# A change to a kernel

A Trainium2 kernel in raw Bass. Each change is traced through the code before it is run; then its result is given, and at the end why.

## The inputs

The reference program's inputs, by name, type and shape:

~~~text
L0_attn_x: float32 [4, 1024, 128]
L0_attn_weight_q: float32 [128, 128]
L0_attn_weight_k: float32 [128, 128]
L0_attn_weight_v: float32 [128, 128]
L0_attn_theta: float32 [128]
L0_ffn_w1_w: float32 [512, 128]
L0_ffn_w1_s: float32 [512]
L0_ffn_w2_w: float32 [512, 128]
L0_ffn_w2_s: float32 [512]
L0_ffn_h1_w: float32 [512, 512]
L0_ffn_h1_s: float32 [512]
L0_ffn_h2_w: float32 [512, 512]
L0_ffn_h2_s: float32 [512]
L0_ffn_w3_w: float32 [128, 512]
L0_ffn_w3_s: float32 [128]
L1_attn_W_in: float32 [128, 256]
L1_attn_b_in: float32 [256]
L1_attn_conv_w: float32 [128, 4]
L1_attn_conv_b: float32 [128]
L1_attn_W_x: float32 [128, 32]
L1_attn_b_x: float32 [32]
L1_attn_A_log: float32 [128, 16]
L1_attn_D_param: float32 [128]
L1_attn_W_out: float32 [128, 128]
L1_attn_b_out: float32 [128]
L1_ffn_w_router: float32 [128]
L1_ffn_W1: float32 [128, 512]
L1_ffn_b1: float32 [512]
L1_ffn_W2: float32 [512, 128]
L1_ffn_b2: float32 [128]
~~~

## The kernel

This version passes the check below. Parts that the changes do not touch are left out, as marked.

~~~python
from contextlib import ExitStack
import numpy as np
import concourse.bass as bass
from concourse import mybir
F32 = mybir.dt.float32
F32R = mybir.dt.float32r
BF16 = mybir.dt.bfloat16
I32 = mybir.dt.int32
ALU = mybir.AluOpType
ACT = mybir.ActivationFunctionType
P = 128
BATCH = 4
SEQ = 1024
HALF = 512
CH = SEQ // P
CPH = HALF // P
HID = 512
KT = HID // P
NSTATE = 16
DPG = P // NSTATE
NGRP = P // DPG
TAPS = 4
CREDIT = 1
MEM_STEPS = CH - 3
TOPK = SEQ // 2
MOD_UP, MOD_DOWN = (0, 9), (6, 12)
GAMMA = 0.96875
EPS = 1e-5
COLS = {}
_at = 0
for _name, _n in [("w1_s", KT), ("w2_s", KT), ("h1_s", KT), ("h2_s", KT), ("w3_s", 1), ("theta", 1),
                  ("b_in", 2), ("conv_w", TAPS), ("conv_b", 1), ("D", 1), ("b_out", 1), ("b1", KT),
                  ("b2", 1), ("b_x", 2), ("A_log", NGRP), ("gamma_col", 1)]:
    COLS[_name] = slice(_at, _at + _n)
    _at += _n
NCOLS = _at
L0_ACT = ([("xnT", g) for g in range(2)] + [("q", g) for g in range(2)]
          + [("z1", 0, 0), ("z1", 0, 1), ("z1", 0, 2), ("u", 0), ("z1", 0, 3), ("u", 1)]
          + [("h1", 0, m) for m in range(KT)] + [("h2", 0, m) for m in range(KT)]
          + [("z1", 1, m) for m in range(KT)] + [("w3", 0)]
          + [("h1", 1, m) for m in range(KT)] + [("h2", 1, m) for m in range(KT)] + [("w3", 1)]
          + [("tok", g) for g in range(2)])
L0_DVE = ([(k, g) for g in range(2) for k in ("scores", "outer")]
          + [("z2", g, m) for g in range(2) for m in range(KT)] + [("s", g) for g in range(2)])
L1_ACT = ([(k, g) for k in ("xnT", "ssm", "score", "gate", "B", "C") for g in range(2)]
          + [("ffn", g, m) for g in range(2) for m in range(KT)])
L1_DVE = [(k, g) for k in ("score_col", "rank") for g in range(2)]
for _gr in range(NGRP):
    L1_DVE += [("xs", _gr, g) for g in range(2)]
    if _gr in MOD_DOWN:
        L1_DVE.append(("ffn", MOD_DOWN.index(_gr)))
L1_DVE += [("out", g) for g in range(2)]
HIDDEN = [(k, g, m) for g, k in ((0, "z"), (0, "h1"), (0, "h2"), (1, "z"), (1, "h1"), (1, "h2")) for m in range(KT)]
HIDDEN_IN_SLOT = [[] for _ in range(NGRP)]
for _k, _g, _slot in (("h2", 0, 1), ("z", 1, 3), ("h1", 1, 7), ("h2", 1, 10)):
    for _m in range(KT):
        HIDDEN_IN_SLOT[_slot + _m // 2].append((_k, _g, _m))
NSPLIT = NGRP - 1
NPLAIN = 3
def after(b, order, job):
    return b * len(order) + (order.index(job) + 1 + CREDIT)
def program(nc, x_tok, x_feat, small, w_in0, h_w, w3T, retention_w, l1_w, w2_l1, decay_mask, gamma_row,
            identity, before_mask, spread, gather, out):
    with ExitStack() as ctx:
        def sb(name, shape, dt=F32):
            return ctx.enter_context(nc.sbuf_tensor(name, shape, dt))
        def ps(name, shape, dt=F32):
            return ctx.enter_context(nc.psum_tensor(name, shape, dt))
        def sem(name):
            return ctx.enter_context(nc.semaphore(name))
# ... lines 71 to 83 left out
        tri = sb("tri", [P, P])
        spr = sb("spr", [P, NGRP // 2, P], F32R)
        gat = sb("gat", [P, 2 * P - DPG], F32R)
        ones = sb("ones", [P, P], BF16)
# ... lines 88 to 91 left out
        qk = sb("qk", [P, P])
        decay = sb("decay", [P, NGRP])
        inexact = sb("inexact", [P, 4])
        inexact_b = sb("inexact_b", [P, 4], BF16)
        inexact_i = sb("inexact_i", [P, 1], I32)
        W_IN, W_B, W_C, W_R, W_OUT, W_1 = (lw[:, 0:2 * P], lw[:, 2 * P:3 * P], lw[:, 3 * P:4 * P],
                                           lw[:, 4 * P:5 * P], lw[:, 5 * P:6 * P], lw[:, 6 * P:])
        xt = sb("xt", [P, CH, P])
# ... lines 100 to 120 left out
        A, B = (hidAh, hidAl), (hidBh, hidBl)
# ... lines 122 to 135 left out
        ynT = sb("ynT", [P, SEQ])
# ... lines 137 to 191 left out
        l1_act_full = sem("l1_act_full")
# ... lines 193 to 223 left out
        NPARAM = 6
        NPARAM_L1 = 5
        hs_ = lambda g: slice(g * HALF, (g + 1) * HALF)
        ck = lambda c: slice(c * P, (c + 1) * P)
        def scale(name, m=0):
            s = COLS[name].start + m
            return col[:, s:s + 1]
# ... lines 231 to 234 left out
        FFN_WEIGHTS = [(raw_w12, w12h[:].rearrange("p a n -> p (a n)"), w12l[:].rearrange("p a n -> p (a n)"))]
# ... lines 236 to 241 left out
        def _(sp):
            def load_x(b):
                sp.wait_ge(l0_dve_full, (b - 1) * len(L0_DVE) + (L0_DVE.index(("outer", 1)) + 1 + CREDIT))
                sp.dma_start(xt[:], x_tok[bass.ds(b, 1)].rearrange("o p c d -> (o p) c d")).then_inc(x_tok_in, 16)
                sp.wait_ge(x1_ready, b * 2 + CREDIT)
                sp.dma_start(xf[:], x_feat[bass.ds(b, 1)].rearrange("o p t -> (o p) t")).then_inc(x_feat_in, 16)
            def store(b):
                for g in range(2):
                    sp.wait_ge(o_ready, b * 2 + (g + 1) + CREDIT)
                    sp.dma_start(out[bass.ds(b, 1), :, hs_(g)].rearrange("o p t -> (o p) t"), res[:, hs_(g)]).then_inc(stored, 16)
# ... lines 252 to 270 left out
        def _(pool):
# ... lines 272 to 275 left out
            def rstd_l0(b):
                pool.wait_ge(aggr0, b + 1 + CREDIT)
                pool.tensor_tensor(ve0[:], mv0[:, :, 1], eps[:], ALU.add).then_inc(eps0, 1)
                pool.wait_ge(eps0, b + 1 + CREDIT)
                pool.tensor_tensor(rstd0[:], ve0[:], half_neg[:], ALU.pow).then_inc(rstd0_ready, 1)
            def rstd_l1(b):
                for g in range(2):
                    c = slice(g * CPH, (g + 1) * CPH)
                    pool.wait_ge(aggr1, b * 2 + (g + 1) + CREDIT)
                    pool.tensor_tensor(ve1[:, c], mv1[:, c, 1], eps[:, c], ALU.add).then_inc(eps1, 1)
                    pool.wait_ge(eps1, b * 2 + (g + 1) + CREDIT)
                    pool.tensor_tensor(rstd1[:, c], ve1[:, c], half_neg[:, c], ALU.pow).then_inc(rstd1_ready, 1)
            def low_xn(b, g):
                pool.wait_ge(l0_act_done, after(b, L0_ACT, ("xnT", g)))
                pool.tensor_tensor(xnTl[:, hs_(g)], xnT[:, hs_(g)], xnTh[:, hs_(g)].bitcast(F32),
                                   ALU.subtract).then_inc(xn_low, 1)
            def scale_q(b, g):
                pool.wait_ge(l0_dve_full, after(b, L0_DVE, ("scores", g)))
                v = lambda t: t[:, hs_(g)].rearrange("p (c i) -> p c i", i=P)
                pool.tensor_tensor(v(qg), v(q), grow[:].rearrange("p (o i) -> p o i", o=1).broadcast_to([P, CPH, P]),
                                   ALU.mult).then_inc(qg_ready, 1)
            def low_hidden(b, kind, g, m):
                k = HIDDEN.index((kind, g, m))
                if kind == "z":
                    pool.wait_ge(z_high, b * 2 * KT + (g * KT + m + 1) + CREDIT)
                else:
                    pool.wait_ge(l0_act_done, after(b, L0_ACT, (kind, g, m)))
                high, low = pair[kind, g]
                pool.tensor_tensor(low[:, m, :], plain[:, k % NPLAIN, :], high[:, m, :].bitcast(F32),
                                   ALU.subtract).then_inc(hidden_low, 1)
            def weigh_states(b, gr):
                if gr == 0:
                    pool.wait_ge(l1_act_done, after(b, L1_ACT, ("C", 1)))
                    pool.wait_ge(y_full, b * 2 + CREDIT)
                pool.wait_ge(states_ready, b * 2 * NGRP + (2 * gr + 2) + CREDIT)
                if gr >= 2:
                    pool.wait_ge(p_low, b * 2 * NSPLIT + 2 * (gr - 1) + CREDIT)
                pool.tensor_tensor(pr[:, gr % 2, :], hs[:, gr % 2, :], Ct[:], ALU.mult).then_inc(p_ready, 1)
            def head(b0, b1):
                if b0 is not None:
                    for g in range(2):
                        scale_q(b0, g)
                    for m in range(KT):
                        low_hidden(b0, "z", 0, m)
                    for m in range(KT):
                        low_hidden(b0, "h1", 0, m)
            def slot(b0, b1, following, k):
                if b0 is not None and k == 15:
                    rstd_l1(b0)
                if b1 is not None:
                    weigh_states(b1, k)
                if b0 is not None:
                    for job in HIDDEN_IN_SLOT[k]:
                        low_hidden(b0, *job)
                if following is not None and k == 8:
                    rstd_l0(following)
            def stage(b0, b1, following):
                head(b0, b1)
                for k in range(NGRP):
                    slot(b0, b1, following, k)
                if following is not None:
                    for g in range(2):
                        low_xn(following, g)
# ... lines 339 to 350 left out
        def _(act):
# ... lines 352 to 362 left out
            for i in (0, 1, 2, 3):
                raw, high, _ = FFN_WEIGHTS[i]
                act.wait_ge(raw_loaded[i], 16)
                act.activation(high, raw, ACT.Copy).then_inc(weight_high, 1)
            def full0(b, job):
                act.wait_ge(l0_act_full, after(b, L0_ACT, job))
                return bank0a[L0_ACT.index(job) % 2]
            def take1(b, job, out_ap, func=ACT.Copy, **kw):
                act.wait_ge(l1_act_full, after(b, L1_ACT, job))
                act.activation(out_ap, bank1a[:], func, **kw).then_inc(l1_act_done, 1)
            def plain_free(eng, b, k):
                if k >= NPLAIN:
                    eng.wait_ge(hidden_low, b * len(HIDDEN) + (k - NPLAIN + 1) + CREDIT)
                else:
                    eng.wait_ge(hidden_low, b * len(HIDDEN) + CREDIT)
            def hidden(b, kind, g, m):
                k = HIDDEN.index((kind, g, m))
                plain_free(act, b, k)
                bank = full0(b, (kind, g, m))
                act.activation(plain[:, k % NPLAIN, :], bank[:], ACT.Gelu, scale=scale(kind + "_s", m))
                act.activation(pair[kind, g][0][:, m, :], bank[:], ACT.Gelu,
                               scale=scale(kind + "_s", m)).then_inc(l0_act_done, 1)
            def z_silu(b, g, m):
                k = HIDDEN.index(("z", g, m))
                plain_free(act, b, k)
                bank = full0(b, ("z1", g, m))
                act.activation(plain[:, k % NPLAIN, :], bank[:], ACT.Silu, scale=scale("w1_s", m)).then_inc(l0_act_done, 1)
            def z_round(b, g, m):
                k = HIDDEN.index(("z", g, m))
                act.wait_ge(l0_dve_done, after(b, L0_DVE, ("z2", g, m)))
                act.activation(pair["z", g][0][:, m, :], plain[:, k % NPLAIN, :], ACT.Copy).then_inc(z_high, 1)
            def gate_l0(b, g):
                bank = full0(b, ("w3", g))
                act.activation(g0[:, hs_(g)], bank[:], ACT.Silu, scale=scale("w3_s")).then_inc(l0_act_done, 1)
            def retention_in(b):
                for g in range(2):
                    bank = full0(b, ("xnT", g))
                    act.activation(xnT[:, hs_(g)], bank[:], ACT.Copy)
                    act.activation(xnTh[:, hs_(g)], bank[:], ACT.Copy).then_inc(l0_act_done, 1)
            def retention_q(b):
                for g in range(2):
                    act.wait_ge(l0_dve_full, b * len(L0_DVE) + CREDIT)
                    bank = full0(b, ("q", g))
                    act.activation(q[:, hs_(g)], bank[:], ACT.Copy).then_inc(l0_act_done, 1)
            def take_u(b, g):
                bank = full0(b, ("u", g))
                act.activation(u[:, hs_(g)], bank[:], ACT.Copy).then_inc(l0_act_done, 1)
            def head(b0, b1):
# ... lines 411 to 417 left out
                    z_round(b0, 0, KT - 1)
                if b1 is not None:
                    act.wait_ge(conv_step, b1 * TAPS + TAPS + CREDIT)
                    act.activation(xc[:], cv[(TAPS - 1) % 2][:], ACT.Silu, bias=scale("conv_b")).then_inc(xc_ready, 1)
                if b1 is not None:
                    for g in range(2):
                        take1(b1, ("gate", g), gate[:, hs_(g)], ACT.Silu, bias=scale("b_in", 1))
                    act.wait_ge(xc_ready, b1 + 1 + CREDIT)
                    for half in range(2):
                        rows = slice(half * P // 2, (half + 1) * P // 2)
                        last = act.activation(xpair[rows, half, :], xc[rows, :], ACT.Copy)
                    last.then_inc(x_high, 1)
                for k in range(2, CH):
                    if b1 is not None and k >= 4:
                        job, to = (("B", Bt), ("C", Ct))[(k - 4) // 2]
                        take1(b1, (job, k % 2), to[:, hs_(k % 2)], ACT.Identity, bias=scale("b_x", (k - 4) // 2))
                    if b0 is not None and k < 2 + KT:
                        hidden(b0, "h1", 0, k - 2)
                if b1 is not None:
                    act.wait_ge(o_ready, b1 * 2 + CREDIT)
                    act.activation(g1[:], srow[:], ACT.Tanh, scale=0.5).then_inc(sig_ready, 1)
                    act.wait_ge(x1_ready, b1 * 2 + (2 + CREDIT))
                    act.wait_ge(stored, b1 * 32 + CREDIT)
                    act.activation(res[:], x1[:], ACT.Copy).then_inc(res_ready, 1)
            def high_states(b, gr):
                act.wait_ge(p_ready, b * NGRP + (gr + 1) + CREDIT)
                for g in range(2):
                    act.wait_ge(y_half, b * 2 * NSPLIT + (max(2 * gr - 1 + g, 0) + CREDIT))
                    act.activation(prh[:, hs_(g)], pr[:, gr % 2, hs_(g)], ACT.Copy).then_inc(p_high, 1)
            def slot(b0, b1, k):
                split_first = b0 is None or not HIDDEN_IN_SLOT[k]
                if b1 is not None and k > 0 and split_first:
                    high_states(b1, k - 1)
                if b1 is not None and k in MOD_UP:
                    g = MOD_UP.index(k)
                    if g == 0:
                        act.wait_ge(l1_dve_full, b1 * len(L1_DVE) + CREDIT)
                    else:
                        act.wait_ge(l1_dve_full, after(b1, L1_DVE, ("ffn", 0)))
                    for m in range(KT):
                        take1(b1, ("ffn", g, m), fh[:, m, :], ACT.Gelu_apprx_tanh, bias=scale("b1", m))
                if b0 is not None:
                    for n, (kind, g, m) in enumerate(HIDDEN_IN_SLOT[k]):
                        if n == 1 and b1 is not None:
                            high_states(b1, k - 1)
                        if kind != "z":
                            hidden(b0, kind, g, m)
                            continue
                        z_silu(b0, g, m)
                        if m > 0:
                            z_round(b0, g, m - 1)
                        if m == KT - 1:
                            z_round(b0, g, m)
                    if k == 5:
                        act.wait_ge(x1_ready, b0 * 2 + CREDIT)
                        gate_l0(b0, 0)
                    elif k == 13:
                        gate_l0(b0, 1)
                if b1 is not None and k == 13:
                    for g in range(2):
                        act.wait_ge(mod_ready, b1 * 2 + (g + 1) + CREDIT)
                        act.activation(g1[:, hs_(g)], g1[:, hs_(g)], ACT.Silu).then_inc(g1_ready, 1)
                if b0 is not None and k == 14:
                    for g in range(2):
                        bank = full0(b0, ("tok", g))
                        act.activation(early[:, hs_(g)], bank[:], ACT.Copy).then_inc(l0_act_done, 1)
            def tail(b0, following):
                if following is not None:
                    retention_in(following)
                if b0 is not None:
                    for g in range(2):
                        act.wait_ge(mod_ready, b0 * 2 + CREDIT)
                        take1(b0, ("xnT", g), ynT[:, hs_(g)])
                if following is not None:
                    retention_q(following)
                if b0 is not None:
                    for g in range(2):
                        act.wait_ge(p_ready, b0 * NGRP + CREDIT)
                        take1(b0, ("ssm", g), ssm[:, TAPS - 1 + g * HALF:TAPS - 1 + (g + 1) * HALF], ACT.Identity,
                              bias=scale("b_in"))
                    for g in range(2):
                        take1(b0, ("score", g), srow[:, hs_(g)])
            def stage(b0, b1, following):
                head(b0, b1)
                for k in range(NGRP):
                    slot(b0, b1, k)
                tail(b0, following)
            retention_in(0)
            retention_q(0)
            act.wait_ge(l1_params, 16 * NPARAM_L1)
            act.activation(gat[:], raw_gat, ACT.Copy)
            act.activation(spr[:].rearrange("p k n -> p (k n)"), raw_spr, ACT.Copy).then_inc(spr_ready, 1)
            act.wait_ge(weight_low, len(FFN_WEIGHTS))
            act.wait_ge(spr_ready, 1)
            stage(0, None, 1)
# ... lines 513 to 517 left out
        def _(pe):
            def open0a(b, job):
                i = L0_ACT.index(job)
                pe.wait_ge(l0_act_done, b * len(L0_ACT) + (max(i - 1, 0) + CREDIT))
                return bank0a[i % 2]
            def open0d(b, job):
                pe.wait_ge(l0_dve_done, b * len(L0_DVE) + (L0_DVE.index(job) + CREDIT))
                return bank0d
            def open1a(b, job):
                pe.wait_ge(l1_act_done, b * len(L1_ACT) + (L1_ACT.index(job) + CREDIT))
                return bank1a
            def open1d(b, job):
                i = L1_DVE.index(job)
                pe.wait_ge(l1_dve_done, b * len(L1_DVE) + (max(i - 1, 0) + CREDIT))
                return bank1d[i % 2]
            def retention_in(b):
                for g in range(2):
                    pe.wait_ge(xn_ready, b * 2 + (g + 1) + CREDIT)
                    bank = open0a(b, ("xnT", g))
                    for c in range(CPH):
                        last = pe.transpose(bank[:, ck(c)], xn[:, g * CPH + c, :], ident[:])
                    last.then_inc(l0_act_full, 1)
            def retention_q(b):
                for g in range(2):
                    bank = open0a(b, ("q", g))
                    pe.wait_ge(l0_act_done, after(b, L0_ACT, ("xnT", g)))
                    pe.matmul(bank[:], qk[:], xnT[:, hs_(g)], start=True, stop=True).then_inc(l0_act_full, 1)
            def scores(b, g):
                bank = open0d(b, ("scores", g))
                pe.wait_ge(l0_act_done, after(b, L0_ACT, ("q", g)))
                for c in range(g * CPH, (g + 1) * CPH):
                    last = pe.matmul(bank[:, ck(c - g * CPH)], xnT[:, ck(c)], q[:, ck(c)], start=True, stop=True)
                last.then_inc(l0_dve_full, 1)
            def outer(b, g):
                pe.wait_ge(xg_ready, b + 1 + CREDIT)
                bank = open0d(b, ("outer", g))
                for c in range(g * CPH, (g + 1) * CPH):
                    last = pe.matmul(bank[:, ck(c - g * CPH)], xg[:, c, :], xn[:, c, :], start=True, stop=True)
                last.then_inc(l0_dve_full, 1)
            def retention_out(b, g):
                bank = open0a(b, ("u", g))
                pe.wait_ge(qg_ready, b * 2 + (g + 1) + CREDIT)
                pe.wait_ge(l0_dve_done, after(b, L0_DVE, ("outer", g)))
                for c in range(g * CPH, (g + 1) * CPH):
                    pe.matmul(bank[:, ck(c - g * CPH)], xn[:, c, :], sc[:, c, :], start=True, stop=False)
                    last = pe.matmul(bank[:, ck(c - g * CPH)], mem[:, c, :], qg[:, ck(c)], start=False, stop=True)
                last.then_inc(l0_act_full, 1)
            def value(b, g):
                bank = open0d(b, ("s", g))
                pe.wait_ge(l0_act_done, after(b, L0_ACT, ("u", g)))
                pe.matmul(bank[:], wv[:], u[:, hs_(g)], start=True, stop=True).then_inc(l0_dve_full, 1)
            def rest(exact):
                def split_product(bank, terms):
                    passes = []
                    for wh, wl, xh, xl in terms:
                        passes += [(wh, xh), (wh, xl)] if exact else [(wh, xh), (wh, xl), (wl, xh)]
                    for n, (w, x) in enumerate(passes):
                        last = pe.matmul(bank[:], w, x, start=(n == 0), stop=(n == len(passes) - 1))
                    return last
                def z1(b, g, m):
                    pe.wait_ge(xn_low, b * 2 + (g + 1) + CREDIT)
                    bank = open0a(b, ("z1", g, m))
                    split_product(bank, [(w12h[:, 0, ck(m)], w12l[:, 0, ck(m)], xnTh[:, hs_(g)],
                                          xnTl[:, hs_(g)])]).then_inc(l0_act_full, 1)
                def z2(b, g, m):
                    pe.wait_ge(xn_low, b * 2 + (g + 1) + CREDIT)
                    bank = open0d(b, ("z2", g, m))
                    split_product(bank, [(w12h[:, 1, ck(m)], w12l[:, 1, ck(m)], xnTh[:, hs_(g)],
                                          xnTl[:, hs_(g)])]).then_inc(l0_dve_full, 1)
                def hidden_ready(b, kind, g):
                    pe.wait_ge(hidden_low, b * len(HIDDEN) + (HIDDEN.index((kind, g, KT - 1)) + 1 + CREDIT))
                def hidden(b, kind, g, m):
                    i = ("h1", "h2").index(kind)
                    source = ("z", "h1")[i]
                    bank = open0a(b, (kind, g, m))
                    hidden_ready(b, source, g)
                    high, low = pair[source, g]
                    split_product(bank, [(hTh[:, i, kt, ck(m)], hTl[:, i, kt, ck(m)], high[:, kt, :], low[:, kt, :])
                                         for kt in range(KT)]).then_inc(l0_act_full, 1)
                def ffn_out(b, g):
                    bank = open0a(b, ("w3", g))
                    hidden_ready(b, "h2", g)
                    high, low = pair["h2", g]
                    split_product(bank, [(w3h[:, kt, :], w3l[:, kt, :], high[:, kt, :], low[:, kt, :])
                                         for kt in range(KT)]).then_inc(l0_act_full, 1)
                def project(b, job, g, w, source=ynT):
                    bank = open1a(b, (job, g))
                    pe.matmul(bank[:], w, source[:, hs_(g)], start=True, stop=True).then_inc(l1_act_full, 1)
                def to_tokens(b):
                    for g in range(2):
                        bank = open0a(b, ("tok", g))
                        pe.wait_ge(x1_ready, b * 2 + (g + 1) + CREDIT)
                        for c in range(CPH):
                            last = pe.transpose(bank[:, ck(c)], x1[:, ck(g * CPH + c)], ident[:])
                        last.then_inc(l0_act_full, 1)
                def norm_to_features(b):
                    for g in range(2):
                        bank = open1a(b, ("xnT", g))
                        pe.wait_ge(yn_ready, b * 2 + (g + 1) + CREDIT)
                        for c in range(CPH):
                            last = pe.transpose(bank[:, ck(c)], yn[:, g * CPH + c, :], ident[:])
                        last.then_inc(l1_act_full, 1)
                def score_column(b, g):
                    bank = open1d(b, ("score_col", g))
                    pe.wait_ge(l1_act_done, after(b, L1_ACT, ("score", g)))
                    for c in range(CPH):
                        last = pe.transpose(bank[:, ck(c)], srow[:, ck(g * CPH + c)], ident[:])
                    last.then_inc(l1_dve_full, 1)
                def rank(b, c, banks):
                    pe.wait_ge(beats_ready, b * CH + (c + 1) + CREDIT)
                    for g in range(2):
                        last = pe.matmul(banks[g][:], ones[:], beats[:, c % 2, hs_(g)],
                                         start=(c == 0), stop=(c == CH - 1))
                        if c == CH - 1:
                            last.then_inc(l1_dve_full, 1)
                    if c < CH - 1:
                        last.then_inc(ranked, 1)
                def mod_up(b, g):
                    for m in range(KT):
                        bank = open1a(b, ("ffn", g, m))
                        pe.matmul(bank[:], W_1[:, ck(m)], ynT[:, hs_(g)], start=True, stop=True).then_inc(l1_act_full, 1)
                def mod_down(b, g):
                    bank = open1d(b, ("ffn", g))
                    pe.wait_ge(l1_act_done, after(b, L1_ACT, ("ffn", g, KT - 1)))
                    for kt in range(KT):
                        last = pe.matmul(bank[:], w2l[:, kt, :], fh[:, kt, :], start=(kt == 0), stop=(kt == KT - 1))
                    last.then_inc(l1_dve_full, 1)
                def spread_x(b, gr):
                    half, k = divmod(gr, NGRP // 2)
                    for g in range(2):
                        bank = open1d(b, ("xs", gr, g))
                        pe.matmul(bank[:], spr[:, k, :], xpair[:, half, hs_(g)], start=True, stop=True).then_inc(l1_dve_full, 1)
                def gather_y(b, gr):
                    if gr == 0:
                        pe.wait_ge(yd_ready, b * 2 + CREDIT)
                    w = gat[:, P - DPG * (gr + 1):2 * P - DPG * (gr + 1)]
                    if gr < NSPLIT:
                        for g in range(2):
                            pe.wait_ge(p_low, b * 2 * NSPLIT + (2 * gr + g + 1) + CREDIT)
                            pe.matmul(ybank[g][:], w, prh[:, hs_(g)], start=(gr == 0), stop=False)
                            pe.matmul(ybank[g][:], w, prl[:, hs_(g)], start=False, stop=False).then_inc(y_half, 1)
                        return
                    pe.wait_ge(p_ready, b * NGRP + (gr + 1) + CREDIT)
                    for g in range(2):
                        pe.matmul(ybank[g][:], w.bitcast(F32), pr[:, gr % 2, hs_(g)], start=False,
                                  stop=True).then_inc(y_full, 1)
                def fill(b0, b1, k):
                    if b1 is not None and k < 2:
                        project(b1, "gate", k, W_IN[:, P:2 * P])
                    if b1 is not None and k >= 4:
                        if k == 4:
                            pe.wait_ge(xc_ready, b1 + 1 + CREDIT)
                        job, w = (("B", W_B), ("C", W_C))[(k - 4) // 2]
                        project(b1, job, k % 2, w, xc)
                    if b0 is not None and 2 <= k < 2 + KT:
                        hidden(b0, "h1", 0, k - 2)
                def head(b0, b1, first=False):
                    for g in range(2):
                        if b0 is not None and not first:
                            scores(b0, g)
                        if b0 is not None:
                            z1(b0, 0, g)
                        if b1 is not None:
                            score_column(b1, g)
                        if b0 is not None and not first:
                            outer(b0, g)
                    if b0 is not None:
                        z2(b0, 0, 0)
                        z1(b0, 0, 2)
                        z2(b0, 0, 1)
                        retention_out(b0, 0)
                        z2(b0, 0, 2)
                        z1(b0, 0, 3)
                        retention_out(b0, 1)
                        z2(b0, 0, 3)
                    if b1 is not None:
                        banks = [open1d(b1, ("rank", g)) for g in range(2)]
                    for c in range(CH):
                        fill(b0, b1, c)
                        if b1 is not None:
                            rank(b1, c, banks)
                    if b1 is not None:
                        pe.wait_ge(x_low, b1 + 1 + CREDIT)
                        spread_x(b1, 0)
                def slot(b0, b1, following, k):
                    if b1 is not None:
                        if k > 1:
                            gather_y(b1, k - 2)
                        if k in MOD_UP:
                            mod_up(b1, MOD_UP.index(k))
                        elif k in MOD_DOWN:
                            mod_down(b1, MOD_DOWN.index(k))
                    if b0 is not None:
                        for kind, g, m in HIDDEN_IN_SLOT[k]:
                            if kind == "z":
                                z1(b0, g, m)
                                z2(b0, g, m)
                            else:
                                hidden(b0, kind, g, m)
                        if k in (5, 13):
                            g = (5, 13).index(k)
                            ffn_out(b0, g)
                            value(b0, g)
                        elif k == 14:
                            to_tokens(b0)
                    if following is not None and k == NGRP - 1:
                        retention_in(following)
                    if b1 is not None:
                        if k < NGRP - 1:
                            spread_x(b1, k + 1)
                def project_out(b, g):
                    bank = open1d(b, ("out", g))
                    pe.wait_ge(yg_ready, b * 2 + (g + 1) + CREDIT)
                    pe.matmul(bank[:], W_OUT, yg[:, hs_(g)], start=True, stop=True).then_inc(l1_dve_full, 1)
                def tail(b0, b1, following):
                    if b0 is not None:
                        norm_to_features(b0)
                    if b1 is not None:
                        gather_y(b1, NGRP - 2)
                        gather_y(b1, NGRP - 1)
                    if following is not None:
                        retention_q(following)
                    for g in range(2):
                        if b0 is not None:
                            pe.wait_ge(l1_act_done, after(b0, L1_ACT, ("xnT", g)))
                            project(b0, "ssm", g, W_IN[:, 0:P])
                        if b1 is not None:
                            project_out(b1, g)
                    if b0 is not None:
                        for g in range(2):
                            project(b0, "score", g, W_R)
                def stage(b0, b1, following, first=False):
                    head(b0, b1, first)
                    for k in range(NGRP):
                        slot(b0, b1, following, k)
                    tail(b0, b1, following)
                stage(0, None, 1, first=True)
                with pe.Fori(0, BATCH - 2) as b:
                    stage(b + 1, b, b + 2)
                stage(BATCH - 1, BATCH - 2, None)
                stage(None, BATCH - 1, None)
            for semaphore in (l0_act_full, l0_dve_full, l1_act_full, l1_dve_full, y_full, y_half, ranked):
                pe.sem_inc(semaphore, CREDIT)
            pe.wait_ge(wk_ready, 1)
            pe.matmul(bank0d[:, 0:P], wq, wk_th, start=True, stop=True).then_inc(qk_full, 1)
            pe.wait_ge(qk_ready, 1)
            retention_in(0)
# ... lines 765 to 770 left out
            pe.wait_ge(inexact_ready, 1)
            pe.matmul(bank1a[:, 0:len(FFN_WEIGHTS)], ones[:], inexact_b[:], start=True, stop=True).then_inc(inexact_full, 1)
            pe.wait_ge(inexact_known, 1)
            has_low = pe.value_load(inexact_i[0:1, 0:1], min_val=0, max_val=P * len(FFN_WEIGHTS))
            with pe.If(has_low):
                rest(exact=False)
            with pe.Else():
                rest(exact=True)
        @block.vector
        def _(dve):
            for semaphore in (stats0, aggr0, xn_ready, xg_ready, l0_dve_done, mem_step, x1_ready, stats1, aggr1,
# ... lines 782 to 784 left out
                dve.sem_inc(semaphore, CREDIT)
            def full0(b, job):
                dve.wait_ge(l0_dve_full, after(b, L0_DVE, job))
            def full1(b, job):
                dve.wait_ge(l1_dve_full, after(b, L1_DVE, job))
                return bank1d[L1_DVE.index(job) % 2]
            def stats_l0(b):
                dve.wait_ge(x_tok_in, b * 16 + 16)
                for c in range(CH):
                    last = dve.bn_stats(st0[:, c, :], xt[:, c, :])
                last.then_inc(stats0, 1)
                dve.wait_ge(stats0, b + 1 + CREDIT)
                dve.memset(wait_carrier[:, 2:3], 0.0)
                for c in range(CH):
                    last = dve.bn_aggr(mv0[:, c, :], st0[:, c, :])
                last.then_inc(aggr0, 1)
# ... lines 801 to 812 left out
            def mask_scores(b, g):
                cs = slice(g * CPH, (g + 1) * CPH)
                full0(b, ("scores", g))
                dve.tensor_tensor(sc[:, cs, :], bank0d[:].rearrange("p (c i) -> p c i", i=P),
                                  mask[:].rearrange("p (o i) -> p o i", o=1).broadcast_to([P, CPH, P]),
                                  ALU.mult).then_inc(l0_dve_done, 1)
            def memory(b, g):
                full0(b, ("outer", g))
                for c in range(g * CPH, (g + 1) * CPH):
# ... lines 822 to 830 left out
                    last.then_inc(mem_step, 1)
            def z_product(b, g, m):
                k = HIDDEN.index(("z", g, m))
                full0(b, ("z2", g, m))
                dve.wait_ge(l0_act_done, after(b, L0_ACT, ("z1", g, m)))
                dve.scalar_tensor_tensor(plain[:, k % NPLAIN, :], bank0d[:], scale("w2_s", m), plain[:, k % NPLAIN, :],
                                         ALU.mult, ALU.mult).then_inc(l0_dve_done, 1)
            def residual_l0(b, g):
                full0(b, ("s", g))
                dve.wait_ge(l0_act_done, after(b, L0_ACT, ("w3", g)))
                dve.wait_ge(res_ready, b + CREDIT)
                dve.tensor_tensor(sg[:, hs_(g)], bank0d[:], g0[:, hs_(g)], ALU.mult).then_inc(l0_dve_done, 1)
                dve.wait_ge(l0_dve_done, after(b, L0_DVE, ("s", g)))
                dve.wait_ge(x_feat_in, b * 16 + 16)
                dve.tensor_tensor(x1[:, hs_(g)], sg[:, hs_(g)], xf[:, hs_(g)], ALU.add).then_inc(x1_ready, 1)
            def stats_l1(b):
                for g in range(2):
                    dve.wait_ge(l0_act_done, after(b, L0_ACT, ("tok", g)))
                    for c in range(g * CPH, (g + 1) * CPH):
                        last = dve.bn_stats(st1[:, c, :], yn[:, c, :])
                    last.then_inc(stats1, 1)
                for g in range(2):
                    dve.wait_ge(stats1, b * 2 + (g + 1) + CREDIT)
                    dve.memset(wait_carrier[:, g:g + 1], 0.0)
                    for c in range(g * CPH, (g + 1) * CPH):
                        last = dve.bn_aggr(mv1[:, c, :], st1[:, c, :])
                    last.then_inc(aggr1, 1)
            def norm_l1(b):
                for g in range(2):
                    dve.wait_ge(rstd1_ready, b * 2 + (g + 1) + CREDIT)
                    dve.wait_ge(aggr1, b * 2 + (g + 1) + CREDIT)
                    for c in range(g * CPH, (g + 1) * CPH):
                        last = dve.tensor_scalar(yn[:, c, :], yn[:, c, :], mv1[:, c, 0:1], rstd1[:, c:c + 1],
                                                 ALU.subtract, ALU.mult)
                    last.then_inc(yn_ready, 1)
            def pad(b):
                dve.wait_ge(p_ready, b * NGRP + CREDIT)
                dve.memset(ssm[:, 0:TAPS - 1], 0.0).then_inc(pad_ready, 1)
            def score_columns(b):
                for g in range(2):
                    bank = full1(b, ("score_col", g))
                    dve.tensor_copy(scol[:, g * CPH:(g + 1) * CPH],
                                    bank[:].rearrange("p (c i) -> p c i", i=P)[:, :, 0]).then_inc(l1_dve_done, 1)
            def convolve(b, k):
                if k == 0:
                    dve.wait_ge(l1_act_done, after(b, L1_ACT, ("ssm", 1)))
                    dve.wait_ge(pad_ready, b + 1 + CREDIT)
                    dve.tensor_scalar(cv[0][:], ssm[:, 0:SEQ], scale("conv_w", 0), None, ALU.mult).then_inc(conv_step, 1)
                else:
                    dve.wait_ge(conv_step, b * TAPS + k + CREDIT)
                    dve.scalar_tensor_tensor(cv[k % 2][:], ssm[:, k:k + SEQ], scale("conv_w", k), cv[(k + 1) % 2][:],
                                             ALU.mult, ALU.add).then_inc(conv_step, 1)
            def low_x(b):
                dve.wait_ge(x_high, b + 1 + CREDIT)
                for half in range(2):
                    rows = slice(half * P // 2, (half + 1) * P // 2)
                    other = slice((1 - half) * P // 2, (2 - half) * P // 2)
                    last = dve.tensor_tensor(xpair[other, half, :], xc[rows, :], xpair[rows, half, :].bitcast(F32),
                                             ALU.subtract)
                last.then_inc(x_low, 1)
            def ties(b):
                dve.wait_ge(l1_dve_done, after(b, L1_DVE, ("score_col", 1)))
                for c in range(CH):
                    dve.scalar_tensor_tensor(tie[:, c, :], srow[:, ck(c)], scol[:, c:c + 1], tri[:],
                                             ALU.is_equal, ALU.mult).then_inc(tie_ready, 1)
# ... lines 896 to 908 left out
            def token_weights(b):
                dve.wait_ge(sig_ready, b + 1 + CREDIT)
                dve.tensor_scalar(g1[:], g1[:], 0.5, 0.5, ALU.mult, ALU.add).then_inc(sigh_ready, 1)
                dve.wait_ge(sigh_ready, b + 1 + CREDIT)
                for g in range(2):
                    bank = full1(b, ("rank", g))
                    dve.scalar_tensor_tensor(g1[:, hs_(g)], bank[:], float(TOPK), g1[:, hs_(g)],
                                             ALU.is_lt, ALU.mult).then_inc(l1_dve_done, 1)
            def mod_update(b, g):
                bank = full1(b, ("ffn", g))
                dve.wait_ge(l1_dve_done, after(b, L1_DVE, ("rank", g)))
                dve.scalar_tensor_tensor(g1[:, hs_(g)], bank[:], scale("b2"), g1[:, hs_(g)],
                                         ALU.add, ALU.mult).then_inc(l1_dve_done, 1)
                dve.wait_ge(l1_dve_done, after(b, L1_DVE, ("ffn", g)))
                dve.tensor_tensor(g1[:, hs_(g)], g1[:, hs_(g)], ynT[:, hs_(g)], ALU.add).then_inc(mod_ready, 1)
            def states(b, gr):
                if gr == 0:
                    dve.wait_ge(l1_act_done, after(b, L1_ACT, ("B", 1)))
                h = hs[:, gr % 2, :]
                dve.wait_ge(p_ready, b * NGRP + (max(gr - 1, 0) + CREDIT))
                for g in range(2):
                    bank = full1(b, ("xs", gr, g))
                    dve.tensor_tensor(h[:, hs_(g)], bank[:], Bt[:, hs_(g)], ALU.mult).then_inc(l1_dve_done, 1)
                for g in range(2):
                    dve.wait_ge(l1_dve_done, after(b, L1_DVE, ("xs", gr, g)))
                    if g == 1:
                        dve.wait_ge(states_ready, b * 2 * NGRP + (2 * gr + 1) + CREDIT)
                    dve.tensor_tensor_scan(h[:, hs_(g)], decay[:, gr:gr + 1].broadcast_to([P, HALF]), h[:, hs_(g)],
                                           0.0 if g == 0 else h[:, HALF - 1:HALF],
                                           ALU.mult, ALU.add).then_inc(states_ready, 1)
            def low_states(b, gr):
                for g in range(2):
                    dve.wait_ge(p_high, b * 2 * NSPLIT + (2 * gr + g + 1) + CREDIT)
                    dve.tensor_tensor(prl[:, hs_(g)], pr[:, gr % 2, hs_(g)], prh[:, hs_(g)].bitcast(F32),
                                      ALU.subtract).then_inc(p_low, 1)
            def gate_y(b):
                for g in range(2):
                    dve.wait_ge(y_full, b * 2 + (g + 1) + CREDIT)
                    dve.scalar_tensor_tensor(yg[:, hs_(g)], xc[:, hs_(g)], scale("D"), ybank[g][:],
                                             ALU.mult, ALU.add).then_inc(yd_ready, 1)
                for g in range(2):
                    dve.wait_ge(yd_ready, b * 2 + (g + 1) + CREDIT)
                    dve.tensor_tensor(yg[:, hs_(g)], yg[:, hs_(g)], gate[:, hs_(g)], ALU.mult).then_inc(yg_ready, 1)
            def output(b):
                for g in range(2):
                    bank = full1(b, ("out", g))
                    dve.wait_ge(g1_ready, b * 2 + (g + 1) + CREDIT)
                    dve.scalar_tensor_tensor(g1[:, hs_(g)], bank[:], scale("b_out"), g1[:, hs_(g)],
                                             ALU.add, ALU.mult).then_inc(l1_dve_done, 1)
                for g in range(2):
                    dve.wait_ge(l1_dve_done, after(b, L1_DVE, ("out", g)))
                    dve.wait_ge(res_ready, b + 1 + CREDIT)
                    dve.tensor_tensor(res[:, hs_(g)], g1[:, hs_(g)], res[:, hs_(g)], ALU.add).then_inc(o_ready, 1)
            def head(b0, b1, first=False):
                for g in range(2):
                    if b0 is not None and not first:
                        mask_scores(b0, g)
                    if b1 is not None:
                        convolve(b1, 2 * g)
                    if b0 is not None and not first:
                        memory(b0, g)
                    if b1 is not None:
                        convolve(b1, 2 * g + 1)
                if b0 is not None:
                    z_product(b0, 0, 0)
                if b1 is not None:
                    score_columns(b1)
                if b0 is not None:
                    z_product(b0, 0, 1)
                if b1 is not None:
                    ties(b1)
                if b0 is not None:
                    z_product(b0, 0, 2)
                    z_product(b0, 0, 3)
                if b1 is not None:
                    compare(b1)
                    low_x(b1)
                    token_weights(b1)
            def slot(b0, b1, following, k):
                if b1 is not None:
                    states(b1, k)
                    if k > 0:
                        low_states(b1, k - 1)
                    if k in MOD_DOWN:
                        mod_update(b1, MOD_DOWN.index(k))
                if b0 is not None:
                    for kind, g, m in HIDDEN_IN_SLOT[k]:
                        if kind == "z":
                            z_product(b0, g, m)
                    if k in (5, 13):
                        residual_l0(b0, (5, 13).index(k))
                    elif k == 14:
                        stats_l1(b0)
                    elif k == 15:
                        norm_l1(b0)
                if following is not None:
                    if k == 7:
                        stats_l0(following)
                    elif k == 9:
                        norm_l0(following)
            def stage(b0, b1, following, first=False):
                head(b0, b1, first)
                for k in range(NGRP):
                    slot(b0, b1, following, k)
                if b1 is not None:
                    gate_y(b1)
                if b0 is not None:
                    pad(b0)
                if b1 is not None:
                    output(b1)
            dve.wait_ge(params, 16 * NPARAM)
            dve.wait_ge(theta_ready, 1)
            dve.tensor_scalar(wk_th, wk, theta1[:, 0:1], theta1[:, 0:1], ALU.mult, ALU.mult).then_inc(wk_ready, 1)
            dve.wait_ge(consts_set, 4)
            stats_l0(0)
            norm_l0(0)
            dve.wait_ge(qk_full, 1)
            dve.tensor_copy(qk[:], bank0d[:, 0:P]).then_inc(qk_ready, 1)
            def low_weights(i):
                raw, high, low = FFN_WEIGHTS[i]
                dve.wait_ge(weight_high, i + 1)
                dve.tensor_tensor(low, raw, high.bitcast(F32), ALU.subtract).then_inc(weight_low, 1)
                dve.wait_ge(weight_low, i + 1)
                dve.tensor_reduce(inexact[:, i:i + 1], low.bitcast(F32), mybir.AxisListType.X, ALU.max,
                                  apply_absolute_value=True).then_inc(inexact_step, 1)
            for i in range(2):
                low_weights(i)
            for g in range(2):
                mask_scores(0, g)
                memory(0, g)
            for i in range(2, len(FFN_WEIGHTS)):
                low_weights(i)
            dve.wait_ge(inexact_step, len(FFN_WEIGHTS))
            dve.tensor_scalar(inexact_b[:], inexact[:], 0.0, None, ALU.not_equal).then_inc(inexact_ready, 1)
            dve.wait_ge(inexact_full, 1)
            dve.tensor_reduce(inexact[:, 0:1], bank1a[:, 0:len(FFN_WEIGHTS)], mybir.AxisListType.X, ALU.add).then_inc(inexact_step, 1)
            dve.wait_ge(inexact_step, len(FFN_WEIGHTS) + 1)
            dve.tensor_copy(inexact_i[:], inexact[:, 0:1]).then_inc(inexact_known, 1)
            dve.wait_ge(l1_params, 16 * NPARAM_L1)
            dve.wait_ge(decay_ready, 1)
            stage(0, None, 1, first=True)
            with dve.Fori(0, BATCH - 2) as b:
                stage(b + 1, b, b + 2)
            stage(BATCH - 1, BATCH - 2, None)
            stage(None, BATCH - 1, None)
def constants():
# ... lines 1055 to 1059 left out
    n, dd = i // DPG, i % DPG
    spread = np.zeros((P, NGRP // 2, P), np.float32)
    for g in range(NGRP // 2):
        for part in range(2):
            spread[part * P // 2 + DPG * g + dd, g, i] = 1.0
# ... lines 1065 to 1070 left out
def kernel(**inputs):
# ... lines 1072 to 1076 left out
    def columns(v):
        return v.reshape(-1, P).T
    def k_tiles(w):
        return w.reshape(-1, P, w.shape[1]).transpose(1, 0, 2)
# ... lines 1081 to 1104 left out
    for name, value in arrays.items():
        arrays[name] = np.ascontiguousarray(value)
        aps[name] = nc.dram_tensor(name, arrays[name].shape, mybir.dt.from_np(arrays[name].dtype),
                                   kind="ExternalInput").ap()
    out = nc.dram_tensor("out", (BATCH, P, SEQ), F32, kind="ExternalOutput").ap()
# ... lines 1110 to 1113 left out
~~~

## The check

Each version is built for the chip and then run in the instruction-level simulator with its race detector on. The run must end, and the outputs must be finite and agree with the reference within bounds. A version can fail by a data race, a semaphore race, a deadlock, NaN or inf, wrong values, a read of memory that it has not written, or a refusal by the build. The simulator fills memory that was never written with NaN and refuses most reads of bytes that still belong to an earlier tile.

## Change 1, to the kernel above

~~~diff
--- before.py
+++ after.py
@@ -24,6 +24,7 @@
 MEM_STEPS = CH - 3
 TOPK = SEQ // 2
 MOD_UP, MOD_DOWN = (0, 9), (6, 12)
+L0_OUT = (5, 13)
 GAMMA = 0.96875
 EPS = 1e-5
 COLS = {}
@@ -445,9 +446,6 @@
                     act.wait_ge(y_half, b * 2 * NSPLIT + (max(2 * gr - 1 + g, 0) + CREDIT))
                     act.activation(prh[:, hs_(g)], pr[:, gr % 2, hs_(g)], ACT.Copy).then_inc(p_high, 1)
             def slot(b0, b1, k):
-                split_first = b0 is None or not HIDDEN_IN_SLOT[k]
-                if b1 is not None and k > 0 and split_first:
-                    high_states(b1, k - 1)
                 if b1 is not None and k in MOD_UP:
                     g = MOD_UP.index(k)
                     if g == 0:
@@ -457,9 +455,7 @@
                     for m in range(KT):
                         take1(b1, ("ffn", g, m), fh[:, m, :], ACT.Gelu_apprx_tanh, bias=scale("b1", m))
                 if b0 is not None:
-                    for n, (kind, g, m) in enumerate(HIDDEN_IN_SLOT[k]):
-                        if n == 1 and b1 is not None:
-                            high_states(b1, k - 1)
+                    for kind, g, m in HIDDEN_IN_SLOT[k]:
                         if kind != "z":
                             hidden(b0, kind, g, m)
                             continue
@@ -477,6 +473,8 @@
                     for g in range(2):
                         act.wait_ge(mod_ready, b1 * 2 + (g + 1) + CREDIT)
                         act.activation(g1[:, hs_(g)], g1[:, hs_(g)], ACT.Silu).then_inc(g1_ready, 1)
+                if b1 is not None and k > 0:
+                    high_states(b1, k - 1)
                 if b0 is not None and k == 14:
                     for g in range(2):
                         bank = full0(b0, ("tok", g))
@@ -632,10 +630,9 @@
                             last.then_inc(l1_dve_full, 1)
                     if c < CH - 1:
                         last.then_inc(ranked, 1)
-                def mod_up(b, g):
-                    for m in range(KT):
-                        bank = open1a(b, ("ffn", g, m))
-                        pe.matmul(bank[:], W_1[:, ck(m)], ynT[:, hs_(g)], start=True, stop=True).then_inc(l1_act_full, 1)
+                def mod_up(b, g, m):
+                    bank = open1a(b, ("ffn", g, m))
+                    pe.matmul(bank[:], W_1[:, ck(m)], ynT[:, hs_(g)], start=True, stop=True).then_inc(l1_act_full, 1)
                 def mod_down(b, g):
                     bank = open1d(b, ("ffn", g))
                     pe.wait_ge(l1_act_done, after(b, L1_ACT, ("ffn", g, KT - 1)))
@@ -700,31 +697,31 @@
                         pe.wait_ge(x_low, b1 + 1 + CREDIT)
                         spread_x(b1, 0)
                 def slot(b0, b1, following, k):
-                    if b1 is not None:
-                        if k > 1:
-                            gather_y(b1, k - 2)
-                        if k in MOD_UP:
-                            mod_up(b1, MOD_UP.index(k))
-                        elif k in MOD_DOWN:
-                            mod_down(b1, MOD_DOWN.index(k))
+                    jobs = []
+                    if b1 is not None and k in MOD_UP:
+                        jobs += [(mod_up, b1, MOD_UP.index(k), m) for m in range(KT)]
                     if b0 is not None:
                         for kind, g, m in HIDDEN_IN_SLOT[k]:
                             if kind == "z":
-                                z1(b0, g, m)
-                                z2(b0, g, m)
+                                jobs += [(z1, b0, g, m), (z2, b0, g, m)]
                             else:
-                                hidden(b0, kind, g, m)
-                        if k in (5, 13):
-                            g = (5, 13).index(k)
-                            ffn_out(b0, g)
-                            value(b0, g)
+                                jobs.append((hidden, b0, kind, g, m))
+                        if k in L0_OUT:
+                            jobs += [(ffn_out, b0, L0_OUT.index(k)), (value, b0, L0_OUT.index(k))]
                         elif k == 14:
-                            to_tokens(b0)
+                            jobs.append((to_tokens, b0))
+                    if b1 is not None and k in MOD_DOWN:
+                        mod_down(b1, MOD_DOWN.index(k))
+                    if b1 is not None and k < NGRP - 1:
+                        spread_x(b1, k + 1)
+                    for n, (job, *what) in enumerate(jobs):
+                        if n == len(jobs) // 2 and b1 is not None and k > 1:
+                            gather_y(b1, k - 2)
+                        job(*what)
+                    if not jobs and b1 is not None and k > 1:
+                        gather_y(b1, k - 2)
                     if following is not None and k == NGRP - 1:
                         retention_in(following)
-                    if b1 is not None:
-                        if k < NGRP - 1:
-                            spread_x(b1, k + 1)
                 def project_out(b, g):
                     bank = open1d(b, ("out", g))
                     pe.wait_ge(yg_ready, b * 2 + (g + 1) + CREDIT)
@@ -987,17 +984,19 @@
             def slot(b0, b1, following, k):
                 if b1 is not None:
                     states(b1, k)
+                if b0 is not None:
+                    for kind, g, m in HIDDEN_IN_SLOT[k]:
+                        if kind == "z":
+                            z_product(b0, g, m)
+                    if k in L0_OUT:
+                        residual_l0(b0, L0_OUT.index(k))
+                if b1 is not None:
                     if k > 0:
                         low_states(b1, k - 1)
                     if k in MOD_DOWN:
                         mod_update(b1, MOD_DOWN.index(k))
                 if b0 is not None:
-                    for kind, g, m in HIDDEN_IN_SLOT[k]:
-                        if kind == "z":
-                            z_product(b0, g, m)
-                    if k in (5, 13):
-                        residual_l0(b0, (5, 13).index(k))
-                    elif k == 14:
+                    if k == 14:
                         stats_l1(b0)
                     elif k == 15:
                         norm_l1(b0)
~~~

### Trace

1. Hunks in order.
 - `L0_OUT = (5, 13)` names a constant that was literal before.
 - ACT `slot`: both earlier placements of `high_states(b1, k - 1)` go, and one call is placed after the Gelu, hidden, gate and Silu work and before the "tok" copies. It touches `prh`, `p_high`, and waits on `p_ready`, `y_half`.
 - PE `mod_up` takes one `m` per call (`bank1a`, `l1_act_full`).
 - PE `slot`: `mod_down` and `spread_x(b1, k + 1)` come first, then the job list with `gather_y(b1, k - 2)` half-way or after an empty list. It touches `bank1d`, `ybank`, `y_half`, `l1_dve_done`.
 - DVE `slot`: `z_product` and `residual_l0` move ahead of `low_states` and `mod_update`.

2. `L0_OUT` and `mod_up`. `L0_OUT.index(k)` gives 0 at 5 and 1 at 13, as `(5, 13).index(k)` did. `jobs` holds `(mod_up, b1, MOD_UP.index(k), m)` and the call unpacks b, g, m. Every job's argument count matches its function: `hidden(b, kind, g, m)`, `z1(b, g, m)`, `ffn_out(b, g)`, `to_tokens(b)`. No new operand or buffer appears.

3. Bank rotation in `bank1d`. Does the PE still write its banks in `L1_DVE` order? The indices are score_col 0-1, rank 2-3, xs gr at 4+2gr up to xs6 at 16 and 17, then ("ffn", 0) at 18, xs7 at 19 and 20. PE slot 6 issues `mod_down(0)` and then `spread_x(7)`; xs6 was issued in slot 5. The order is 16, 17, 18, 19, 20, as DVE consumes it. Closed by the list construction `if _gr in MOD_DOWN: L1_DVE.append(...)`.

4. `bank0a` and `bank0d` order. Slot 3's jobs are z1, z2 for m 0 and 1; slot 5's are `ffn_out` then `value`. The sequence of "z1", "h1", "h2", "w3" jobs on the PE is unchanged, because the list keeps the old order and only `gather_y` falls between them. ACT also takes hidden work in the same order. Closed.

5. `prh` and `prl` reuse. Can ACT overwrite `prh` while an older gather reads it? `high_states` waits `y_half` at `max(2 * gr - 1 + g, 0) + CREDIT`. For gr=1: g=0 needs 1 event, g=1 needs 2, which are `gather_y(0)` g=0 and g=1. The increment is on the `prl` matmul, the last reader of both halves. `low_states` writes `prl` only after `p_high`, so it inherits that order. No race opens here.

6. Liveness for early slots of a stage with `b1` (first the Fori's `stage(b + 1, b, b + 2)`). PE slot 2 issues `spread_x(3)` before `gather_y(0)`. xs3 g=1 has i=11, and `max(i - 1, 0)` asks for 10 completions, so jobs 0 to 9, the last being xs2 g=1. That product is in DVE slot 2's `states(2)`, after `low_states(0)` of DVE slot 1. `low_states(0)` needs `high_states(0)` in ACT slot 1, whose `y_half` demand is 0 events. ACT slot 1 first does hidden h2 0 and 1, which PE slot 1 has issued. No cycle.

7. Slot 3: `spread_x(4)` g=1 has i=13 and needs xs3 g=1 (index 11). `states(3)` follows `low_states(1)` of DVE slot 2, which needs `high_states(1)`, which needs `y_half` 1 and 2 from `gather_y(0)` in PE slot 2. That gather is earlier on the PE queue. The pattern holds for plain slots: `spread_x(k + 1)` needs `states(k)`, after `low_states(k - 2)`, whose `high_states(k - 2)` needs `gather_y(k - 3)` of slot k-1. Slots 4 and 5 stay alive on it.

8. Slot 6, where ffn sits between xs6 and xs7. PE order is now `mod_down(b1, 0)`, `spread_x(b1, 7)`, then, since `HIDDEN_IN_SLOT[6]` is empty, 6 is in neither `MOD_UP` nor `L0_OUT`, and `jobs` is empty, `gather_y(b1, 4)`.
 - `mod_down(0)`: i=18, needs 17 completions, up to xs6 g=0. `states(6)` follows `low_states(4)`, which needs `gather_y(3)` of PE slot 5. Satisfied. Its fh wait is met by ACT slot 0.
 - `spread_x(7)` g=0: i=19, needs 18 completions, up to xs6 g=1. Satisfied.
 - `spread_x(7)` g=1: i=20, needs 19 completions, jobs 0 to 18, and job 18 is ("ffn", 0).
 The question is who completes job 18 and what stands before it.

9. Job 18 completes in DVE `mod_update(b1, 0)`: `scale("b2"), g1[:, hs_(g)], ALU.add, ALU.mult).then_inc(l1_dve_done, 1)`. In DVE slot 6 the order is `states(6)`, nothing for layer 0, `low_states(5)`, then `mod_update(0)`. DVE is strict FIFO by the Trainium skill's TensorE page, and its waits sit in the program ahead, so `mod_update(0)` cannot begin before the wait of `low_states(5)` passes.
 - `low_states(5)` g=0 waits `p_high` at `b * 2 * NSPLIT + 11 + CREDIT`; 11 is the first increment of `high_states(5)`.
 - `high_states(5)` is issued in ACT slot 6 and waits `y_half` at `max(2 * 5 - 1 + 0, 0) = 9` events plus CREDIT for this b.
 - Events 1 to 8 come from `gather_y(0)` to `gather_y(3)`, two each, in PE slots 2 to 5. Event 9 is g=0 of `gather_y(4)`.
 - `gather_y(4)` stands after `spread_x(7)` in PE slot 6.

10. Can another increment break the ring? `y_half` rises only in `gather_y` and by the one CREDIT, which the thresholds count. `l1_dve_done` rises only in score columns, token weights, states, mod_update and output, all in DVE order; slot 7's `states(7)` is later still. So PE holds at xs7 g=1 for DVE, DVE at `low_states(5)` for ACT, ACT at `high_states(5)` for PE. In the old order `gather_y(b1, k - 2)` came before `mod_down`, supplying event 9 first. The ring depends on no timing.

11. Remaining places. Slot 12 has the same shape: `spread_x(13)` g=1 needs ("ffn", 1), and `gather_y(10)` follows. On DVE, moving `z_product` earlier is guarded by `l0_dve_full` and `l0_act_done`, so `plain` gains no unordered access; `residual_l0` keeps its "w3" and `res_ready` waits. The first stage has `b1` None and passes through.

12. Weighing. Nothing points to a build refusal, race or bad value ahead of slot 6. The three-engine ring at slot 6 of the first stage with a `b1` is certain on every schedule, so the forecast is a run that stops with PE, DVE and ACT waiting on each other.

Verdict before the run: it deadlocks (chance of passing: 3 in 100).

### Result

The version deadlocked.

~~~text
DeadlockException: Deadlock detected!
simulate(): machine quiescent with 9 timeline(s) still parked — deadlock:
  Core 0: PE waits for DVE, DVE waits for ACT, ACT waits for PE.
  The program has branches, so an instruction said to be still to come may never run.
  Core 0: PE is stuck at I-5062 (Matmult, kernel.py:646): l1_dve_done (Sem121) is 19 and must be >= 20. DVE I-6602 (TensorCopy, kernel.py:869) adds 1 on each pass of its loop, and DVE is stuck in that loop at I-6940; 119 more instructions would add to it.
  Core 0: DVE is stuck at I-6940 (TensorTensor, kernel.py:939): p_high (Sem126) is 11 and must be >= 12. ACT I-1024 (Activation, kernel.py:447) adds 1 on each pass of its loop, and ACT is stuck in that loop at I-1146; 89 more instructions would add to it.
  Core 0: ACT is stuck at I-1146 (Activation, kernel.py:447): y_half (Sem128) is 9 and must be >= 10. PE I-4906 (Matmult, kernel.py:655) adds 1 on each pass of its loop, and PE is stuck in that loop at I-5062; 89 more instructions would add to it.
  Core 0: SP is stuck at I-91 (DMACopy, kernel.py:248): x1_ready (Sem102) is 4 and must be >= 5. DVE I-6910 (TensorTensor, kernel.py:842) adds 1 on each pass of its loop, and DVE is stuck in that loop at I-6940; 3 more instructions would add to it.
  Core 0: PL is stuck at I
~~~

## Trying a fix

Steps 8 and 9 found it: PE at 19 of 20 awaits `mod_update(0)`, DVE in `low_states(5)` has 11 of 12, ACT in `high_states(5)` has 9 of 10. Slot 12 repeats it. The repair must complete "ffn" before `low_states`; swapping them on DVE keeps the late `gather_y`.

~~~diff
--- before.py
+++ after.py
@@ -992,8 +992,8 @@
                         residual_l0(b0, L0_OUT.index(k))
                 if b1 is not None:
+                    if k in MOD_DOWN:
+                        mod_update(b1, MOD_DOWN.index(k))
                     if k > 0:
                         low_states(b1, k - 1)
-                    if k in MOD_DOWN:
-                        mod_update(b1, MOD_DOWN.index(k))
                 if b0 is not None:
                     if k == 14:
~~~

`mod_update` needs only `mod_down`, already issued on PE, and earlier DVE work. It frees xs7 g=1, then `gather_y(4)`, `high_states(5)` and `low_states(5)` follow; slot 12 runs alike. Counts and bank order stay unchanged, and `g1` keeps its waits. The risk is a second ring in slots 7 to 15 that the first hid; tracing the half-way gathers through slots 9, 13 and 14 shows none, so a pass is likely. Chance of passing: 93 in 100.

The patched version passed the check.

The run confirms that the swap removes the ring at slots 6 and 12 and that no second ring follows in slots 7 to 15. It cures the fault and keeps the late `gather_y` on PE. In those two slots it gives up starting `low_states` ahead of the "ffn" products: they now wait for `mod_down` and `mod_update`. The statement that the repair must complete "ffn" before `low_states` is too strong: by the printed code, putting `gather_y(b1, k - 2)` ahead of `spread_x(b1, k + 1)` in those two slots would also break the ring, at the price of the late `gather_y` there (not run). The printed slots show no further place to mend. The patched version was not run on a chip.

## Why change 1 failed

The rule is in the code's own in-order queues and thresholds: a wait must not stand ahead, on its own queue, of work that its fulfilment needs through other queues. Before the change DVE already ran `low_states` ahead of `mod_update`; PE's `gather_y(b1, k - 2)` ahead of `mod_down` and `spread_x` protected these lines. A chip would hang too: the Trainium skill's page on debugging hangs lists an unsatisfiable set of semaphore waits as a cause (not run).

The trace in hindsight. The forecast was right, and by the true cause. Step 9 decided it, with steps 8 and 10 closing the ring.

One false step. Step 10: "`l1_dve_done` rises only in score columns, token weights, states, mod_update and output". It also rises by `CREDIT`: 18 finished jobs read 19 in the message. `dve.sem_inc(semaphore, CREDIT)` is printed, but the part of its list that would name `l1_dve_done` is likely on left-out lines. The ring is unaffected.

The failing run bears out that slots 1 to 5 stay live (steps 6 and 7) in the first stage with a `b1`. It never reached the slot 12 ring of step 11; the patched version makes the same swap there and ran through it.

To carry over. When a producer's work is moved later on one engine's queue, as `gather_y` was behind `spread_x`, follow each wait now ahead of it through the other engines' queue orders at every slot, and with most care at the irregular ones, here those in `MOD_DOWN`, where an extra job enters the bank rotation.
